# A change to a kernel

A Trainium2 kernel in Tile for eight cores. Each change is traced through the code before it is run; then its result is given, and at the end why.

## The inputs

From the reference program:

~~~python
kernel_name = 'mk_adj_preln_d1_adj_r2_b7f4cd'
_drawn_inputs = setup_float32
def setup_float32(seed: int=0):
    np.random.seed(seed)
    _w = jnp.asarray
    def _rec_inputs():
        import jax
        import jax.numpy as jnp
        _gk = jax.random.key(0)
        x = -0.0005207 + 1.001 * jax.random.normal(jax.random.fold_in(_gk, 1), (4096, 128), jnp.float32)
        _a = jax.random.bernoulli(jax.random.fold_in(_gk, 2), 0.00195312, (4096, 4096))
        _a = jnp.logical_or(_a, jnp.swapaxes(_a, -1, -2))
        _a = jnp.logical_or(_a, jnp.eye(4096, dtype=bool))
        _af = _a.astype(jnp.float32)
        adj = _af
        return (x, adj)
    x, adj = _rec_inputs()
    def _L0_gnn_setup():
        import jax, jax.numpy as jnp
        import numpy as np
        N = 4096
        EMB = 128
        EDGE_P = 0.004
        LN_EPS = 1e-05
        def _layernorm(h, g, b):
            mu = jnp.mean(h, axis=-1, keepdims=True)
            var = jnp.mean(jnp.square(h - mu), axis=-1, keepdims=True)
            return (h - mu) * jax.lax.rsqrt(var + LN_EPS) * g + b
        key = jax.random.key(0)
        ks = jax.random.split(key, 10)
        x = jax.random.normal(ks[0], (N, EMB), dtype=jnp.float32)
        adj = (jax.random.uniform(ks[1], (N, N)) < EDGE_P).astype(jnp.float32)
        adj = jnp.fill_diagonal(adj, 1.0, inplace=False)
        s = 1.0 / np.sqrt(EMB)
        W1 = jax.random.normal(ks[2], (EMB, EMB), dtype=jnp.float32) * s
        b1 = jax.random.normal(ks[3], (EMB,), dtype=jnp.float32) * s
        W2 = jax.random.normal(ks[4], (EMB, EMB), dtype=jnp.float32) * s
        b2 = jax.random.normal(ks[5], (EMB,), dtype=jnp.float32) * s
        W3 = jax.random.normal(ks[6], (EMB, EMB), dtype=jnp.float32) * s
        b3 = jax.random.normal(ks[7], (EMB,), dtype=jnp.float32) * s
        ones = jnp.ones((EMB,), jnp.float32)
        zeros = jnp.zeros((EMB,), jnp.float32)
        return {'x': x, 'adj': adj, 'W1': W1, 'b1': b1, 'W2': W2, 'b2': b2, 'W3': W3, 'b3': b3, 'g1': ones, 'be1': zeros, 'g2': ones, 'be2': zeros, 'g3': ones, 'be3': zeros}
    _L0_gnn_all = _L0_gnn_setup()
    _L0_gnn_in = {k: v for k, v in _L0_gnn_all.items() if k in ('W1', 'b1', 'W2', 'b2', 'W3', 'b3', 'g1', 'be1', 'g2', 'be2', 'g3', 'be3')}
    del _L0_gnn_all
    return {'x': x, 'adj': adj, 'L0_gnn_W1': _L0_gnn_in['W1'], 'L0_gnn_b1': _L0_gnn_in['b1'], 'L0_gnn_W2': _L0_gnn_in['W2'], 'L0_gnn_b2': _L0_gnn_in['b2'], 'L0_gnn_W3': _L0_gnn_in['W3'], 'L0_gnn_b3': _L0_gnn_in['b3'], 'L0_gnn_g1': _L0_gnn_in['g1'], 'L0_gnn_be1': _L0_gnn_in['be1'], 'L0_gnn_g2': _L0_gnn_in['g2'], 'L0_gnn_be2': _L0_gnn_in['be2'], 'L0_gnn_g3': _L0_gnn_in['g3'], 'L0_gnn_be3': _L0_gnn_in['be3']}
def setup_float32(seed=0):
    import zlib
    import numpy as np
    out = dict(_drawn_inputs(seed))
    spreads = {'L0_gnn_g1': (1.0, 0.2),
     'L0_gnn_be1': (0.0, 0.1),
     'L0_gnn_g2': (1.0, 0.2),
     'L0_gnn_be2': (0.0, 0.1),
     'L0_gnn_g3': (1.0, 0.2),
     'L0_gnn_be3': (0.0, 0.1)}
    factors = {}
    for name, (base, spread) in spreads.items():
        noise = np.random.default_rng([zlib.crc32(name.encode()), seed]).standard_normal(out[name].shape)
        drawn = base * np.exp(spread * noise) if base else spread * noise
        out[name] = jnp.asarray(drawn.astype(out[name].dtype))
    for name, factor in factors.items():
        out[name] = (out[name] * factor).astype(out[name].dtype)
    return out
def setup_inputs():
    return {k: jnp.asarray(v).astype(jnp.bfloat16) for k, v in setup_float32(0).items()}
~~~

## The kernel

This version passes the check below.

~~~python
import concourse.bass as bass
import concourse.tile as tile
from concourse import mybir
F32 = mybir.dt.float32
BF16 = mybir.dt.bfloat16
ALU = mybir.AluOpType
ACTF = mybir.ActivationFunctionType
R = 8
NB = 4
E = 128
EPS = 1e-5
GROUPS = [list(range(8))]
BUFS = 7
DEG = {5: 0, 8: 1, 12: 2}
RSUM_DVE = (6, 7, 9, 11, 15)
RSUM_ACT = (12,)
ACT_EVAC = (0, 2, 4, 6, 8, 10, 12, 14)
EARLY = {11: (0, 0), 12: (1, 0), 13: (2, 0)}
ENGINES = {mybir.EngineType.PE, mybir.EngineType.DVE, mybir.EngineType.Activation, mybir.EngineType.Pool,
           mybir.EngineType.SP}
CORES = ("core_a", "core_b", "hbm")
def input_shard_spec():
    return {"x": (CORES, None), "adj": (CORES, None)}
def kernel(tc, ins, outs):
    nc = tc.nc
    P = "L0_gnn_"
    ins = {k: (v[:] if len(v.shape) == 1 else v[:, :]) for k, v in ins.items()}
    out = outs[0][:, :]
    adj_v = ins["adj"].rearrange("(b p) c -> b p c", b=NB)
    x_v = ins["x"].rearrange("(b p) e -> p b e", b=NB)
    with tc.sbuf_pool(name="sb", bufs=1) as sb, \
         tc.sbuf_pool(name="adjp", bufs=BUFS) as adjp, \
         tc.psum_pool(name="pst", bufs=3) as pst, \
         tc.psum_pool(name="psa", bufs=1) as psa, \
         tc.psum_pool(name="psm", bufs=1) as psm:
        def S(shape, dt, name):
            return sb.tile(shape, dt, name=name)
        adj_sb = [None] * 16
        junk = S([128, 1024], BF16, "junk")
        junka = S([128, 1024], BF16, "junka")
        part = S([128, 16], F32, "part")
        x_sb = S([128, NB, E], BF16, "x_sb")
        W = [S([128, E], BF16, f"w{l}") for l in range(3)]
        bb = [S([128, E], BF16, f"bb{l}") for l in range(3)]
        gcol = [S([128, 1], BF16, f"gc{l}") for l in range(2)]
        bcol = [S([128, 1], BF16, f"bc{l}") for l in range(2)]
        grow = [S([128, E], BF16, f"gr{l}") for l in range(3)]
        brow = [S([128, E], BF16, f"br{l}") for l in range(3)]
        def row(name):
            return ins[P + name].unsqueeze(0).to_broadcast([128, E])
        def col(name):
            return ins[P + name].unsqueeze(1)
        recv = [[S([128, R, E], BF16, f"rv{l}_{b}") for b in range(NB)] for l in range(3)]
        fin = [S([64, R, 2, E], BF16, f"fin{b}") for b in range(NB)]
        shared = [t[:] for r_ in recv for t in r_] + [t[:] for t in fin]
        ov = out.rearrange("(r b p q) e -> b p r q e", r=R, b=NB, q=2)
        adjT = [S([128, R * NB, 128], BF16, f"adjT{b}") for b in range(NB)]
        deg4, sqd4, dinv4, epsd4, epsdd4 = [S([128, NB], F32, n) for n in ("deg", "sqd", "dinv", "epsd", "epsdd")]
        deg, sqd, dinv, epsd, epsd2 = [[t[:, b:b + 1] for b in range(NB)] for t in (deg4, sqd4, dinv4, epsd4, epsdd4)]
        res = [None] * NB
        bd = [[None] * NB, [None] * NB]
        bed = [[None] * NB, [None] * NB]
        xo = [None] * NB
        Wf, bf = [None, None], [None, None]
        def lhs(a, r, b):
            return adjT[a][:, NB * r + b, :]
        with tc.collective(replica_groups=GROUPS, shared_outs=shared, sems=17) as cc, \
             tc.manual_schedule(engines=ENGINES):
            def exchange(dst, src, k):
                inc = cc.remote_dma_broadcast_einops(
                    dst, src, remote_sem=cc.sems[k], repeat="R p f -> S p R f")
                cc.wait_inc(cc.sems[k], inc, acquire=[dst])
            wz = S([128, 512], BF16, "wz")
            nc.vector.memset(wz[:], 0.0)
            wp = psa.tile([128, 512], F32, name="wp", tag="acc2")
            def warm_pe(n):
                for _ in range(n):
                    nc.tensor.matmul(wp[:], lhsT=wz[:, :128], rhs=wz[:], start=True, stop=True)
            idb = S([128, 128], BF16, "idb")
            nc.gpsimd.memset(idb[:], 0.0)
            nc.gpsimd.affine_select(out=idb[:], in_=idb[:], compare_op=ALU.not_equal, fill=1.0,
                                    base=0, pattern=[[-1, 128]], channel_multiplier=1)
            b1r = S([128, E], BF16, "b1r")
            nc.gpsimd.memset(b1r[:], 0.0)
            oner = S([128, 128], BF16, "oner")
            nc.gpsimd.memset(oner[:], 1.0)
            ones = S([128, 1], BF16, "ones")
            nc.vector.memset(ones[:], 1.0)
            epsc = S([128, 1], F32, "epsc")
            nc.vector.memset(epsc[:], EPS)
            def load(k):
                adj_sb[k] = adjp.tile([128, 1024], BF16, name="adj", tag="adj")
                nc.sync.dma_start(out=adj_sb[k][:], in_=adj_v[k // 4, :, k % 4 * 1024:(k % 4 + 1) * 1024])
            def late_loads():
                for l in range(2):
                    nc.sync.dma_start(out=W[l + 1][:], in_=ins[P + f"W{l+2}"])
                    nc.sync.dma_start(out=gcol[l][:], in_=col(f"g{l+1}"))
                    nc.sync.dma_start(out=bcol[l][:], in_=col(f"be{l+1}"))
                    nc.sync.dma_start(out=bb[l + 1][:], in_=row(f"b{l+2}"))
                for l in range(3):
                    nc.sync.dma_start(out=grow[l][:], in_=row(f"g{l+1}"))
                    nc.sync.dma_start(out=brow[l][:], in_=row(f"be{l+1}"))
            warm = S([128, 1], F32, "warm")
            nc.scalar.activation(warm[:], epsc[:], ACTF.Sqrt)
            h0 = S([128, NB, E], BF16, "h0")
            h0t = S([128, NB, 128], BF16, "h0t")
            st0 = S([128, NB, 6], F32, "st0")
            mv0 = S([128, NB, 2], F32, "mv0")
            rs0 = S([128, NB], F32, "rs0")
            nm0 = S([128, 1], F32, "nm0")
            def l0_stats():
                for b in range(NB):
                    nc.vector.bn_stats(st0[:, b, :], x_sb[:, b, :])
                for b in range(NB):
                    nc.vector.bn_aggr(mv0[:, b, :], st0[:, b, :])
            def l0_sqrt():
                nc.scalar.activation(rs0[:], mv0[:, :, 1], ACTF.Sqrt, bias=epsc[:])
            def l0_norm():
                nc.vector.reciprocal(rs0[:], rs0[:])
                nc.vector.scalar_tensor_tensor(nm0[:], mv0[:, 3, 0:1], -1.0, rs0[:, 3:4], op0=ALU.mult, op1=ALU.mult)
                for b in range(3):
                    eng = nc.vector if b < 2 else nc.gpsimd
                    eng.tensor_scalar(h0[:, b, :], x_sb[:, b, :], mv0[:, b, 0:1], rs0[:, b:b + 1],
                                      op0=ALU.subtract, op1=ALU.mult)
            def l0_norm3():
                nc.scalar.activation(h0[:, 3, :], x_sb[:, 3, :], ACTF.Identity, bias=nm0[:], scale=rs0[:, 3:4])
            def l0_t():
                pt = psa.tile([128, NB, 128], BF16, name="l0t", tag="acc0")
                for b in range(NB):
                    nc.tensor.transpose(pt[:, b, :], h0[:, b, :], idb[:])
                nc.vector.tensor_scalar(h0t[:], pt[:], 0.0, None, op0=ALU.max)
            h1 = [None] * NB
            def l0_mm():
                pm = psa.tile([128, NB, E], F32, name="l0m", tag="acc3")
                for b in range(NB):
                    nc.tensor.matmul(pm[:, b, :], lhsT=oner[:], rhs=b1r[:], start=True, stop=False)
                    nc.tensor.matmul(pm[:, b, :], lhsT=h0t[:, b, :], rhs=W[0][:], start=False, stop=True)
                    h1[b] = pm[:, b, :]
            cen = S([128, 128], BF16, "cen")
            G, bcb = [None, None], [None, None]
            def fold_prep(l):
                gcf = S([128, 1], F32, f"gcf{l}")
                nc.vector.tensor_copy(gcf[:], gcol[l][:])
                bcb[l] = S([128, 128], BF16, f"bcb{l}")
                nc.vector.tensor_copy(bcb[l][:], bcol[l][:].to_broadcast([128, 128]))
                G[l] = S([128, E], BF16, f"G{l}")
                nc.vector.tensor_scalar(G[l][:], W[l + 1][:], gcf[:], None, op0=ALU.mult)
            def fold(l):
                pm = pst.tile([128, 2, E], F32, name="pmf", tag="u")
                nc.tensor.matmul(pm[:, 0, :], lhsT=cen[:], rhs=G[l][:], start=True, stop=True)
                nc.tensor.matmul(pm[:, 1, :], lhsT=bcb[l][:], rhs=W[l + 1][:], start=True, stop=True)
                Wf[l] = S([128, E], BF16, f"wf{l}")
                nc.scalar.copy(Wf[l][:], pm[:, 0, :])
                bf[l] = S([128, E], F32, f"bf{l}")
                nc.vector.tensor_tensor(bf[l][:], pm[:, 1, :], bb[l + 1][:], op=ALU.add)
            def mk_bd(l, b):
                bd[l][b] = S([128, E], F32, f"bd{l}_{b}")
                nc.gpsimd.tensor_scalar(bd[l][b][:], bf[l][:], dinv[b], None, op0=ALU.mult)
            def mk_bed(l, b):
                bed[l][b] = S([128, E], F32, f"bed{l}_{b}")
                nc.gpsimd.tensor_scalar(bed[l][b][:], brow[l][:], sqd[b], None, op0=ALU.mult)
            def mk_xo(b):
                xo[b] = S([128, E], F32, f"xo{b}")
                nc.gpsimd.tensor_tensor(xo[b][:], x_sb[:, b, :], brow[2][:], op=ALU.add)
            def rsum_dve(k):
                nc.vector.tensor_scalar(junk[:], adj_sb[k][:], 1.0, 0.0, op0=ALU.mult, op1=ALU.add,
                                        accum_out=part[:, k:k + 1])
            def trans(k):
                b, c = divmod(k, 4)
                pt = pst.tile([128, 8, 128], BF16, name="ptr", tag="u")
                for g in range(8):
                    nc.tensor.transpose(pt[:, g, :], adj_sb[k][:, 128 * g:128 * g + 128], idb[:])
                dst = adjT[b][:, 8 * c:8 * c + 8, :]
                if k in ACT_EVAC:
                    nc.scalar.copy(dst, pt[:])
                else:
                    nc.vector.tensor_copy(dst, pt[:])
                if k in (7, 9, 11):
                    rsum_dve(k)
                if k in RSUM_ACT:
                    nc.scalar.activation(junka[:], adj_sb[k][:], ACTF.Copy, accum_out=part[:, k:k + 1])
            pr = psm.tile([128, NB], F32, name="pr")
            on_pe = [k for k in range(16) if k not in RSUM_DVE + RSUM_ACT]
            def rows(k):
                if k not in on_pe:
                    return
                b, c = divmod(k, 4)
                mine = [j for j in on_pe if j // 4 == b]
                for g in range(8 * c, 8 * c + 8):
                    nc.tensor.matmul(pr[:, b:b + 1], lhsT=adjT[b][:, g, :], rhs=ones[:],
                                     start=(k == mine[0] and g == 8 * c), stop=(k == mine[-1] and g == 8 * c + 7))
            def degree(b):
                ks = range(4 * b, 4 * b + 4)
                if all(k in on_pe for k in ks):
                    nc.vector.tensor_copy(deg[b], pr[:, b:b + 1])
                elif not any(k in on_pe for k in ks):
                    nc.vector.tensor_reduce(deg[b], part[:, 4 * b:4 * b + 4], axis=mybir.AxisListType.X, op=ALU.add)
                else:
                    d = [part[:, k:k + 1] for k in ks if k not in on_pe]
                    if len(d) == 1:
                        nc.vector.tensor_tensor(deg[b], pr[:, b:b + 1], d[0], op=ALU.add)
                    else:
                        if len(d) == 3:
                            nc.vector.tensor_tensor(d[0], d[0], d[2], op=ALU.add)
                        nc.vector.scalar_tensor_tensor(deg[b], pr[:, b:b + 1], d[0], d[1], op0=ALU.add, op1=ALU.add)
                nc.scalar.activation(sqd[b], deg[b], ACTF.Sqrt)
            def send0(b):
                nc.vector.reciprocal(dinv[b], sqd[b])
                hs = S([128, E], BF16, f"hs0_{b}")
                nc.vector.tensor_scalar(hs[:], h1[b], dinv[b], None, op0=ALU.mult)
                exchange(recv[0][b][:], hs[:], b)
            def make_layer(l):
                acc = [None] * NB
                def agg(a, b, rs=range(R)):
                    if b == 0 and rs[0] == 0:
                        acc[a] = psa.tile([128, E], F32, name=f"acc{a}", tag=f"acc{a}")
                    for r in rs:
                        nc.tensor.matmul(acc[a][:], lhsT=lhs(a, r, b), rhs=recv[l][b][:, r, :],
                                         start=(b == 0 and r == 0), stop=(b == NB - 1 and r == R - 1))
                return acc, agg
            warm_pe(6)
            nc.gpsimd.tensor_scalar(cen[:], idb[:], 1.0 / E, None, op0=ALU.subtract)
            for k in range(BUFS):
                load(k)
                if k == 1:
                    nc.sync.dma_start(out=x_sb[:], in_=x_v)
                elif k == 4:
                    nc.sync.dma_start(out=W[0][:], in_=ins[P + "W1"])
                    nc.sync.dma_start(out=b1r[0:1, :], in_=ins[P + "b1"].unsqueeze(0))
            l0_stats()
            def mk_res0(b):
                res[b] = S([128, E], F32, f"res0_{b}")
                nc.scalar.mul(res[b][:], h1[b], sqd[b])
            for k in range(16):
                if k == 15:
                    rsum_dve(15)
                trans(k)
                if k == 0:
                    l0_sqrt()
                elif k == 1:
                    l0_norm()
                elif k == 2:
                    l0_norm3()
                if k >= 2:
                    rows(k - 2)
                if k == 4:
                    l0_t()
                elif k == 5:
                    l0_mm()
                if k + BUFS - 2 < 16 and k >= 2:
                    load(k + BUFS - 2)
                if k in DEG:
                    degree(DEG[k])
                if k - 1 in DEG:
                    send0(DEG[k - 1])
                if k == 6:
                    rsum_dve(6)
                if k == 11:
                    acc, agg = make_layer(0)
                if k in EARLY:
                    agg(*EARLY[k])
            late_loads()
            agg(0, 1)
            rows(14)
            degree(3)
            send0(3)
            for b in (3, 0, 1, 2):
                mk_res0(b)
            agg(1, 1)
            agg(2, 1)
            fold_prep(0)
            fold_prep(1)
            agg(0, 2)
            agg(1, 2)
            fold(0)
            fold(1)
            nc.vector.tensor_scalar(epsd4[:], deg4[:], EPS, None, op0=ALU.mult)
            nc.vector.tensor_tensor(epsdd4[:], deg4[:], epsd4[:], op=ALU.mult)
            agg(3, 0)
            def epi_y(l, a, acc):
                y[a] = S([128, E], F32 if l == 2 else BF16, f"y{l}_{a}")
                nc.vector.scalar_tensor_tensor(y[a][:], acc[a][:], 0.0, res[a][:], op0=ALU.max, op1=ALU.add)
            def epi_stats(l, a):
                st = S([128, 6], F32, f"st{l+1}_{a}")
                mv[a] = S([128, 2], F32, f"mv{l+1}_{a}")
                rp[a] = S([128, 1], F32, f"rp{l}_{a}")
                nc.vector.bn_stats(st[:], y[a][:])
                return lambda: nc.vector.bn_aggr(mv[a][:], st[:])
            def epi_t(l, a):
                yt[a] = S([128, 128], BF16, f"yt{l}_{a}")
                pt = pst.tile([128, 128], BF16, name="pt", tag="u")
                nc.tensor.transpose(pt[:], y[a][:], idb[:])
                nc.scalar.copy(yt[a][:], pt[:])
                nc.scalar.activation(rp[a][:], mv[a][:, 1:2], ACTF.Sqrt, bias=epsd2[a], scale=deg[a])
            def epi_rcp(a):
                nc.vector.reciprocal(rp[a][:], rp[a][:])
            def epi_mm(l, a):
                pm = pst.tile([128, E], F32, name="pm", tag="u")
                nc.tensor.matmul(pm[:], lhsT=yt[a][:], rhs=Wf[l][:], start=True, stop=True)
                hs = S([128, E], BF16, f"hs{l+1}_{a}")
                nc.vector.scalar_tensor_tensor(hs[:], pm[:], rp[a][:], bd[l][a][:], op0=ALU.mult, op1=ALU.add)
                exchange(recv[l + 1][a][:], hs[:], (l + 1) * NB + a)
            def epi_res(l, a):
                ds = S([128, 1], F32, f"ds{l}_{a}")
                nc.vector.tensor_scalar(ds[:], deg[a], rp[a][:], None, op0=ALU.mult)
                nm = S([128, 1], F32, f"nm{l}_{a}")
                nc.vector.tensor_scalar(nm[:], mv[a][:, 0:1], ds[:], -1.0, op0=ALU.mult, op1=ALU.mult)
                u = S([128, E], F32, f"u{l}_{a}")
                nc.scalar.activation(u[:], y[a][:], ACTF.Identity, bias=nm[:], scale=ds[:])
                t = S([128, E], F32, f"t{l}_{a}")
                nc.gpsimd.tensor_tensor(t[:], u[:], grow[l][:], op=ALU.mult)
                res[a] = S([128, E], F32, f"res{l+1}_{a}")
                nc.gpsimd.tensor_tensor(res[a][:], t[:], bed[l][a][:], op=ALU.add)
            def out_sqrt(a):
                nc.scalar.activation(rp[a][:], mv[a][:, 1:2], ACTF.Sqrt, bias=epsd[a])
            t2 = [S([128, E], F32, f"t2_{a}") for a in range(NB)]
            def out_t(a):
                nc.vector.scalar_tensor_tensor(t2[a][:], y[a][:], mv[a][:, 0:1], grow[2][:],
                                               op0=ALU.subtract, op1=ALU.mult)
            def out_o(a):
                o = S([128, E], BF16, f"o_{a}")
                nc.vector.scalar_tensor_tensor(o[:], t2[a][:], rp[a][:], xo[a][:], op0=ALU.mult, op1=ALU.add)
                n = 2 if a == NB - 1 else 1
                w = 64 // n
                for h in range(n):
                    k = 3 * NB + a + h
                    dst = fin[a][w * h:w * h + w, :, :, :]
                    inc = 0
                    for q in range(2):
                        inc += cc.remote_dma_broadcast_einops(
                            dst[:, :, q, :], o[2 * w * h + q:2 * w * (h + 1):2, :],
                            remote_sem=cc.sems[k], repeat="R p f -> S p R f")
                    cc.wait_inc(cc.sems[k], inc, acquire=[dst])
                    nc.sync.dma_start(out=ov[a, w * h:w * h + w], in_=dst)
            y, mv, rp, yt = [None] * NB, [None] * NB, [None] * NB, [None] * NB
            EXTRA = {1: (3, 1), 2: (2, 2), 3: (3, 2)}
            for l in range(2):
                if l:
                    acc, agg = make_layer(l)
                    for b in (0, 1):
                        for a in range(NB):
                            agg(a, b)
                            if b == 0:
                                if a == 0:
                                    epi_t(0, NB - 1)
                                elif a == 1:
                                    epi_rcp(NB - 1)
                                    epi_mm(0, NB - 1)
                            if b == 1:
                                epi_res(l - 1, a)
                if l == 0:
                    for b in range(NB):
                        mk_bd(0, b)
                for b in range(NB):
                    mk_bed(l, b)
                for a in range(NB):
                    if l:
                        agg(a, 2)
                    elif a:
                        agg(*EXTRA[a])
                    if a:
                        epi_t(l, a - 1)
                    agg(a, 3)
                    epi_y(l, a, acc)
                    if a:
                        epi_rcp(a - 1)
                    aggr = epi_stats(l, a)
                    if a:
                        epi_mm(l, a - 1)
                    aggr()
                for b in range(NB):
                    if l == 0:
                        mk_bd(1, b)
                    else:
                        mk_xo(b)
            acc, agg = make_layer(2)
            agg(0, 0)
            epi_t(1, NB - 1)
            agg(1, 0)
            epi_rcp(NB - 1)
            epi_mm(1, NB - 1)
            for a in range(NB):
                epi_res(1, a)
            agg(0, 1)
            agg(1, 1)
            agg(2, 0, range(3))
            agg(0, 2)
            agg(1, 2)
            agg(0, 3)
            epi_y(2, 0, acc)
            g0 = epi_stats(2, 0)
            agg(1, 3)
            g0()
            out_sqrt(0)
            epi_y(2, 1, acc)
            out_t(0)
            epi_rcp(0)
            g1 = epi_stats(2, 1)
            out_o(0)
            g1()
            out_sqrt(1)
            out_t(1)
            epi_rcp(1)
            out_o(1)
            for a in (2, 3):
                for b in range(NB):
                    agg(a, b, range(3 if a == 2 and b == 0 else 0, R))
                epi_y(2, a, acc)
                epi_stats(2, a)()
                out_sqrt(a)
                out_t(a)
                epi_rcp(a)
                out_o(a)
~~~

## The check

Each version is built for the chip and then run in the instruction-level simulator with its race detector on. The run must end, and the outputs must be finite and agree with the reference within bounds. A version can fail by a data race, a semaphore race, a deadlock, NaN or inf, wrong values, a read of memory that it has not written, or a refusal by the build. The simulator fills memory that was never written with NaN and refuses most reads of bytes that still belong to an earlier tile. Tile gives a tile its slot at its first write; tiles of one tag take their slots in the order in which the code first writes them, while other ready work may be reordered; a deadlock over slots is found when the kernel is built.

## Change 1, to the kernel above

~~~diff
--- before.py
+++ after.py
@@ -10,12 +10,10 @@
 E = 128
 EPS = 1e-5
 GROUPS = [list(range(8))]
-BUFS = 7
-DEG = {5: 0, 8: 1, 12: 2}
-RSUM_DVE = (6, 7, 9, 11, 15)
-RSUM_ACT = (12,)
+RSUM_DVE = (7, 10, 11, 15)
+RSUM_ACT = (6, 14)
 ACT_EVAC = (0, 2, 4, 6, 8, 10, 12, 14)
-EARLY = {11: (0, 0), 12: (1, 0), 13: (2, 0)}
+EARLY = {8: ((0, 0), (1, 0)), 9: ((2, 0),), 11: ((0, 1),), 12: ((1, 1),), 13: ((2, 1),)}
 ENGINES = {mybir.EngineType.PE, mybir.EngineType.DVE, mybir.EngineType.Activation, mybir.EngineType.Pool,
            mybir.EngineType.SP}
 CORES = ("core_a", "core_b", "hbm")
@@ -29,7 +27,7 @@
     adj_v = ins["adj"].rearrange("(b p) c -> b p c", b=NB)
     x_v = ins["x"].rearrange("(b p) e -> p b e", b=NB)
     with tc.sbuf_pool(name="sb", bufs=1) as sb, \
-         tc.sbuf_pool(name="adjp", bufs=BUFS) as adjp, \
+         tc.sbuf_pool(name="adjp", bufs=16) as adjp, \
          tc.psum_pool(name="pst", bufs=3) as pst, \
          tc.psum_pool(name="psa", bufs=1) as psa, \
          tc.psum_pool(name="psm", bufs=1) as psm:
@@ -76,21 +74,28 @@
             def warm_pe(n):
                 for _ in range(n):
                     nc.tensor.matmul(wp[:], lhsT=wz[:, :128], rhs=wz[:], start=True, stop=True)
+            b1r = S([128, E], BF16, "b1r")
+            nc.gpsimd.memset(b1r[:], 0.0)
             idb = S([128, 128], BF16, "idb")
             nc.gpsimd.memset(idb[:], 0.0)
             nc.gpsimd.affine_select(out=idb[:], in_=idb[:], compare_op=ALU.not_equal, fill=1.0,
                                     base=0, pattern=[[-1, 128]], channel_multiplier=1)
-            b1r = S([128, E], BF16, "b1r")
-            nc.gpsimd.memset(b1r[:], 0.0)
             oner = S([128, 128], BF16, "oner")
             nc.gpsimd.memset(oner[:], 1.0)
             ones = S([128, 1], BF16, "ones")
             nc.vector.memset(ones[:], 1.0)
+            mhalf = S([128, 1], F32, "mhalf")
+            nc.vector.memset(mhalf[:], -0.5)
             epsc = S([128, 1], F32, "epsc")
             nc.vector.memset(epsc[:], EPS)
+            loads = [None] * 16
             def load(k):
                 adj_sb[k] = adjp.tile([128, 1024], BF16, name="adj", tag="adj")
-                nc.sync.dma_start(out=adj_sb[k][:], in_=adj_v[k // 4, :, k % 4 * 1024:(k % 4 + 1) * 1024])
+                loads[k] = nc.sync.dma_start(out=adj_sb[k][:], in_=adj_v[k // 4, :, k % 4 * 1024:(k % 4 + 1) * 1024])
+                if 5 <= k <= 14:
+                    tc.add_manual_dep(loads[k].ins, loads[k - 4].ins.name,
+                                      mybir.DependencyInfo(mybir.DependencyClass.Sync, mybir.DependencyReason.DATA),
+                                      reason="short load queue")
             def late_loads():
                 for l in range(2):
                     nc.sync.dma_start(out=W[l + 1][:], in_=ins[P + f"W{l+2}"])
@@ -100,6 +105,9 @@
                 for l in range(3):
                     nc.sync.dma_start(out=grow[l][:], in_=row(f"g{l+1}"))
                     nc.sync.dma_start(out=brow[l][:], in_=row(f"be{l+1}"))
+            nc.sync.dma_start(out=x_sb[:], in_=x_v)
+            nc.scalar.dma_start(out=W[0][:], in_=ins[P + "W1"])
+            nc.scalar.dma_start(out=b1r[0:1, :], in_=ins[P + "b1"].unsqueeze(0))
             warm = S([128, 1], F32, "warm")
             nc.scalar.activation(warm[:], epsc[:], ACTF.Sqrt)
             h0 = S([128, NB, E], BF16, "h0")
@@ -113,16 +121,13 @@
                     nc.vector.bn_stats(st0[:, b, :], x_sb[:, b, :])
                 for b in range(NB):
                     nc.vector.bn_aggr(mv0[:, b, :], st0[:, b, :])
-            def l0_sqrt():
+            def l0_norm():
                 nc.scalar.activation(rs0[:], mv0[:, :, 1], ACTF.Sqrt, bias=epsc[:])
-            def l0_norm():
                 nc.vector.reciprocal(rs0[:], rs0[:])
                 nc.vector.scalar_tensor_tensor(nm0[:], mv0[:, 3, 0:1], -1.0, rs0[:, 3:4], op0=ALU.mult, op1=ALU.mult)
                 for b in range(3):
-                    eng = nc.vector if b < 2 else nc.gpsimd
-                    eng.tensor_scalar(h0[:, b, :], x_sb[:, b, :], mv0[:, b, 0:1], rs0[:, b:b + 1],
-                                      op0=ALU.subtract, op1=ALU.mult)
-            def l0_norm3():
+                    nc.vector.tensor_scalar(h0[:, b, :], x_sb[:, b, :], mv0[:, b, 0:1], rs0[:, b:b + 1],
+                                            op0=ALU.subtract, op1=ALU.mult)
                 nc.scalar.activation(h0[:, 3, :], x_sb[:, 3, :], ACTF.Identity, bias=nm0[:], scale=rs0[:, 3:4])
             def l0_t():
                 pt = psa.tile([128, NB, 128], BF16, name="l0t", tag="acc0")
@@ -171,14 +176,14 @@
                 for g in range(8):
                     nc.tensor.transpose(pt[:, g, :], adj_sb[k][:, 128 * g:128 * g + 128], idb[:])
                 dst = adjT[b][:, 8 * c:8 * c + 8, :]
+                if k in RSUM_ACT:
+                    nc.scalar.activation(junka[:], adj_sb[k][:], ACTF.Copy, accum_out=part[:, k:k + 1])
                 if k in ACT_EVAC:
                     nc.scalar.copy(dst, pt[:])
+                elif k < 15:
+                    nc.vector.tensor_copy(dst, pt[:])
                 else:
-                    nc.vector.tensor_copy(dst, pt[:])
-                if k in (7, 9, 11):
-                    rsum_dve(k)
-                if k in RSUM_ACT:
-                    nc.scalar.activation(junka[:], adj_sb[k][:], ACTF.Copy, accum_out=part[:, k:k + 1])
+                    return lambda: nc.vector.tensor_copy(dst, pt[:])
             pr = psm.tile([128, NB], F32, name="pr")
             on_pe = [k for k in range(16) if k not in RSUM_DVE + RSUM_ACT]
             def rows(k):
@@ -189,23 +194,13 @@
                 for g in range(8 * c, 8 * c + 8):
                     nc.tensor.matmul(pr[:, b:b + 1], lhsT=adjT[b][:, g, :], rhs=ones[:],
                                      start=(k == mine[0] and g == 8 * c), stop=(k == mine[-1] and g == 8 * c + 7))
-            def degree(b):
-                ks = range(4 * b, 4 * b + 4)
-                if all(k in on_pe for k in ks):
+            def send0(b):
+                d = [part[:, k:k + 1] for k in range(4 * b, 4 * b + 4) if k not in on_pe]
+                if d:
+                    nc.vector.scalar_tensor_tensor(deg[b], pr[:, b:b + 1], d[0], d[1], op0=ALU.add, op1=ALU.add)
+                else:
                     nc.vector.tensor_copy(deg[b], pr[:, b:b + 1])
-                elif not any(k in on_pe for k in ks):
-                    nc.vector.tensor_reduce(deg[b], part[:, 4 * b:4 * b + 4], axis=mybir.AxisListType.X, op=ALU.add)
-                else:
-                    d = [part[:, k:k + 1] for k in ks if k not in on_pe]
-                    if len(d) == 1:
-                        nc.vector.tensor_tensor(deg[b], pr[:, b:b + 1], d[0], op=ALU.add)
-                    else:
-                        if len(d) == 3:
-                            nc.vector.tensor_tensor(d[0], d[0], d[2], op=ALU.add)
-                        nc.vector.scalar_tensor_tensor(deg[b], pr[:, b:b + 1], d[0], d[1], op0=ALU.add, op1=ALU.add)
-                nc.scalar.activation(sqd[b], deg[b], ACTF.Sqrt)
-            def send0(b):
-                nc.vector.reciprocal(dinv[b], sqd[b])
+                nc.gpsimd.tensor_tensor(dinv[b], deg[b], mhalf[:], op=ALU.pow)
                 hs = S([128, E], BF16, f"hs0_{b}")
                 nc.vector.tensor_scalar(hs[:], h1[b], dinv[b], None, op0=ALU.mult)
                 exchange(recv[0][b][:], hs[:], b)
@@ -218,60 +213,61 @@
                         nc.tensor.matmul(acc[a][:], lhsT=lhs(a, r, b), rhs=recv[l][b][:, r, :],
                                          start=(b == 0 and r == 0), stop=(b == NB - 1 and r == R - 1))
                 return acc, agg
-            warm_pe(6)
+            warm_pe(7)
             nc.gpsimd.tensor_scalar(cen[:], idb[:], 1.0 / E, None, op0=ALU.subtract)
-            for k in range(BUFS):
+            for k in range(16):
                 load(k)
+            late_loads()
+            l0_stats()
+            l0_norm()
+            acc, agg = make_layer(0)
+            def early(k):
+                for u in EARLY.get(k, ()):
+                    agg(*u)
+            for k in range(16):
+                if k == 11:
+                    rsum_dve(k)
+                if k == 15:
+                    rows(13)
+                    rsum_dve(15)
+                evac15 = trans(k)
+                if k == 10:
+                    rsum_dve(10)
                 if k == 1:
-                    nc.sync.dma_start(out=x_sb[:], in_=x_v)
+                    l0_t()
+                elif k == 2:
+                    rows(0)
+                elif k == 3:
+                    rows(1)
+                    l0_mm()
                 elif k == 4:
-                    nc.sync.dma_start(out=W[0][:], in_=ins[P + "W1"])
-                    nc.sync.dma_start(out=b1r[0:1, :], in_=ins[P + "b1"].unsqueeze(0))
-            l0_stats()
-            def mk_res0(b):
+                    rows(2)
+                    rows(3)
+                    send0(0)
+                elif k == 6:
+                    rows(4)
+                    rows(5)
+                    rsum_dve(7)
+                    send0(1)
+                elif k == 10:
+                    rows(8)
+                    rows(9)
+                elif k == 11:
+                    send0(2)
+                elif k == 14:
+                    rows(12)
+                early(k)
+            send0(3)
+            evac15()
+            nc.scalar.activation(sqd4[:], deg4[:], ACTF.Sqrt)
+            for b in (3, 0, 1, 2):
                 res[b] = S([128, E], F32, f"res0_{b}")
                 nc.scalar.mul(res[b][:], h1[b], sqd[b])
-            for k in range(16):
-                if k == 15:
-                    rsum_dve(15)
-                trans(k)
-                if k == 0:
-                    l0_sqrt()
-                elif k == 1:
-                    l0_norm()
-                elif k == 2:
-                    l0_norm3()
-                if k >= 2:
-                    rows(k - 2)
-                if k == 4:
-                    l0_t()
-                elif k == 5:
-                    l0_mm()
-                if k + BUFS - 2 < 16 and k >= 2:
-                    load(k + BUFS - 2)
-                if k in DEG:
-                    degree(DEG[k])
-                if k - 1 in DEG:
-                    send0(DEG[k - 1])
-                if k == 6:
-                    rsum_dve(6)
-                if k == 11:
-                    acc, agg = make_layer(0)
-                if k in EARLY:
-                    agg(*EARLY[k])
-            late_loads()
-            agg(0, 1)
-            rows(14)
-            degree(3)
-            send0(3)
-            for b in (3, 0, 1, 2):
-                mk_res0(b)
-            agg(1, 1)
-            agg(2, 1)
+            agg(0, 2)
+            agg(1, 2)
+            agg(2, 2)
             fold_prep(0)
             fold_prep(1)
-            agg(0, 2)
-            agg(1, 2)
             fold(0)
             fold(1)
             nc.vector.tensor_scalar(epsd4[:], deg4[:], EPS, None, op0=ALU.mult)
@@ -333,7 +329,7 @@
                     cc.wait_inc(cc.sems[k], inc, acquire=[dst])
                     nc.sync.dma_start(out=ov[a, w * h:w * h + w], in_=dst)
             y, mv, rp, yt = [None] * NB, [None] * NB, [None] * NB, [None] * NB
-            EXTRA = {1: (3, 1), 2: (2, 2), 3: (3, 2)}
+            EXTRA = {1: (3, 1), 2: (3, 2)}
             for l in range(2):
                 if l:
                     acc, agg = make_layer(l)
@@ -356,7 +352,7 @@
                 for a in range(NB):
                     if l:
                         agg(a, 2)
-                    elif a:
+                    elif a in EXTRA:
                         agg(*EXTRA[a])
                     if a:
                         epi_t(l, a - 1)
~~~

### Trace

1. Hunks in order.
- Constants: `BUFS` and `DEG` go. `RSUM_DVE = (7, 10, 11, 15)`, `RSUM_ACT = (6, 14)`, and `EARLY` now holds tuples of `(a, b)` from trip 8 on.
- Pool `adjp`: 7 to 16 slots of tag `adj`.
- Setup: `b1r` memset moves ahead of `idb`; new `mhalf`; `load` gains manual dependencies on `loads[k - 4]`.
- DMAs: `x_sb` is issued first on sync; `W[0]` and `b1r[0:1]` go on the scalar queue.
- `l0_norm` absorbs the sqrt and the block 3 normalisation, and block 2 moves from Pool to Vector.
- `trans`: the ACT row sum precedes the evacuation, and trip 15 returns its evacuation as a lambda.
- `degree` merges into `send0`; `dinv` comes from a Pool `pow`.
- Main loop rewritten; `sqd4` is computed once, after `send0(3)`.
- `EXTRA` loses `(2, 2)` and moves `(3, 2)` to `a == 2`.

2. Space: one `adj` tile is 1024 × 2 = 2048 bytes per partition, so the pool grows from 14 to 32 KiB. The large others are `adjT` 4 × 8192 = 32 KiB, `recv` 12 × 2048 = 24 KiB and `fin` 4 × 4096 = 16 KiB. With the small tiles, this is far below the roughly 208 KiB that the Trainium skill's page "SBUF — State Buffer" gives as usable. PSUM keeps 3 banks for `u`, 4 for `acc0` to `acc3` and 1 for `pr`: 8 banks.

3. Can the load queue block itself? Loads 0 to 4 have no manual edge; `load(5)` names load 1, and `load(14)` names load 10. Each edge runs from the later load to an earlier one on the same queue, and 16 slots mean no load waits for a release. `late_loads()` follows `load(15)` and needs no compute. There is no cycle.

4. New operands and early layer-0 inputs. `b1r` is zeroed by `nc.gpsimd.memset(b1r[:], 0.0)` before the row DMA is written, so Tile orders the two writes. `mhalf` is [128,1] F32, set to -0.5 before any `send0`. `nc.gpsimd.tensor_tensor(dinv[b], deg[b], mhalf[:], op=ALU.pow)` has only SBUF operands; on whether Pool takes `pow` the Trainium skill does not say. Degrees are at least 1 because of the identity in the adjacency, so the power is finite. In `l0_norm`, `rs0` is written by the sqrt, then by the reciprocal, before its uses.

5. Degree sums: `on_pe` is 0, 1, 2, 3, 4, 5, 8, 9, 12, 13. `rows` calls come on trip 2 (0), 3 (1), 4 (2, 3), 6 (4, 5), 10 (8, 9), 14 (12) and 15 (13), so every member appears. Block 0 takes the copy branch; blocks 1, 2 and 3 each have exactly two parts: (6, 7), (10, 11), (14, 15). `part` 6 is written in `trans(6)` and `part` 7 by `rsum_dve(7)`, ahead of `send0(1)`; 10 and 11 precede `send0(2)`; 14 and 15 precede `send0(3)`. The `pr` groups share a bank, but block 0 ends with `rows(3)` before `rows(4)` opens block 1, so each start flag clears only bits of finished groups, in line with the zero-region rule of "PSUM — Partial Sum Buffer". This closes.

6. Slots of the shared PSUM tags. `acc0`: `l0t` is read by the `h0t` instruction on trip 1, long before `agg(0, 0)` on trip 8. `acc2`: `wp` is finished after the warm-up matmuls. `acc3`: `l0m` lives until the `res` multiplications after `send0(3)`; `agg(3, 0)` is written after those. None of the readers of `l0m` needs `acc3` of layer 0, so no slot cycle appears.

7. Do the early aggregations have their stationary operand? `lhs(a, r, b)` is `adjT[a][:, NB * r + b, :]`, and r runs 0 to 7, so `agg(a, 0)` reads chunks 0, 4, ..., 28 of `adjT[a]`. `trans(k)` uses `b, c = divmod(k, 4)` and writes chunks 8c to 8c+7 of `adjT[b]`. A full `adjT[a]` therefore needs trips 4a to 4a+3.
- Trip 8: `agg(0, 0)` needs trips 0 to 3 and `agg(1, 0)` trips 4 to 7. Both are written.
- Trip 9: `EARLY` gives `(2, 0)`, and `early(k)` runs at the end of the trip. `adjT[2]` needs trips 8 to 11, but only `trans(8)` (chunks 0 to 7) and `trans(9)` (chunks 8 to 15) have been written.
- For r = 4 to 7, the matmuls read chunks 16, 20, 24 and 28. Chunks 16 to 23 come from `trans(10)`, 24 to 31 from `trans(11)`, both later in the code.

8. Could something order or fill those chunks anyway? `adjT` has no memset, and each `adjT{b}` is a separate tile of the one-slot `sb` pool. Tile builds dependencies from accesses in code order: when the read at trip 9 is traced, no write of chunks 16 to 28 exists. The later copies from trips 10 and 11 become writes after a read, which wait for the matmuls rather than feed them. The accesses are thus ordered in the wrong direction, so this is no unordered race. The previous table had `13: (2, 0)`, after `trans(11)`; that margin is gone.

9. Remaining early units: `(0, 1)` on trip 11 and `(1, 1)` on 12 read complete `adjT[0]` and `adjT[1]`; `(2, 1)` on 13 follows `trans(11)`. `(0, 2)`, `(1, 2)` and `(2, 2)` come after the loop. Row 3 runs `(3, 0)`, `(3, 1)`, `(3, 2)`, `(3, 3)`, with `evac15()` written before all of them. `sqd4` precedes both `mk_bed` and the `res` multiplications. Exchanges keep their semaphore indices 0 to 16. Nothing else fails.

10. Weighing: the read on trip 9 happens on every schedule and every core, since the bytes of chunks 16, 20, 24 and 28 have no writer ahead of it. Ignored, it would put NaN into `acc[2]` and onward; met first is the matmul's read of unwritten SBUF. The uncertain `pow` ranks below it. The forecast is a failure by a read of memory never written, with NaN as the downstream form of the same fault.

Verdict before the run: it reads memory that it has not written, or goes out of bounds (chance of passing: 3 in 100).

### Result

The version read memory that it had not written, or went out of bounds.

~~~text
concourse.bass_interp.WorkerFailure: Worker process crashed during simulation: 1 (exit code 1), 2 (exit code 1), 4 (exit code 1), 5 (exit code 1), 6 (exit code 1), 7 (exit code 1), 8 (exit code 1)
Worker 1 raised RuntimeError: Attempt to read data for sbuf tensor adjT2_147 (id: 43) accessed memory that's uninitialized
(The other workers' errors are in this exception's `raised`, and on stderr.)
~~~

## Trying a fix

Step 7 found this. The message's adjT2 is `adjT[2]`, read on worker 1 by `agg(2, 0)` from the `EARLY` entry for trip 9. A repair must place that unit after `trans(11)` and before `(2, 1)`; trip 11 is the first such place.

~~~diff
--- before.py
+++ after.py
@@ -14,5 +14,5 @@
 RSUM_ACT = (6, 14)
 ACT_EVAC = (0, 2, 4, 6, 8, 10, 12, 14)
-EARLY = {8: ((0, 0), (1, 0)), 9: ((2, 0),), 11: ((0, 1),), 12: ((1, 1),), 13: ((2, 1),)}
+EARLY = {8: ((0, 0), (1, 0)), 11: ((0, 1), (2, 0)), 12: ((1, 1),), 13: ((2, 1),)}
 ENGINES = {mybir.EngineType.PE, mybir.EngineType.DVE, mybir.EngineType.Activation, mybir.EngineType.Pool,
            mybir.EngineType.SP}
~~~

`early(11)` runs after `trans(11)`, so chunks 0 to 31 of `adjT[2]` are written before `agg(2, 0)` reads them. That unit still opens `acc[2]` before `(2, 1)` on trip 13 and needs only the exchange of `send0(0)`. No tile or semaphore count changes. The crash lay past `agg(0, 0)`, so the Pool `pow` had likely already run; a later fault hidden by the crash is the remaining risk. Chance of passing: 91 in 100.

The patched version passed the check.

The patched version passed in the build and the simulator, and it was not run on a chip. The patch cures the fault: `agg(2, 0)` now follows `trans(11)` in code order. It gives up only the early place of that one unit, which the change had put on trip 9; the other early units, the load edges and the new row sums stay. No other printed place shows the same slip.

## Why change 1 failed

The rule that decides the case comes from the kernel's code: `agg(a, b)` strides over chunks from all four column groups of `adjT[a]`, so trips 4a to 4a+3 have to be written before it. Before the change, `13: (2, 0)` kept that unit behind the last of them.

A chip would be harmed too (not run): it would multiply leftover SBUF bytes into `acc[2]`.

The trace in hindsight. The forecast before the first run was right, and step 7 decided it. The message names neither the chunk nor the matmul, but `agg(2, 0)` is the only read of that tensor placed ahead of the writes of chunks that it reads; `rows(8)` and `rows(9)` on trip 10 also come before `trans(11)`, but read only chunks 0 to 15, which `trans(8)` and `trans(9)` have written.

The pass of the patched version settles the doubt left in step 4 about `pow` on Pool, for the build and simulator only, since that line is unchanged there. It also bears out the closings of steps 2, 3, 5 and 6 on space, load edges, degree sums and PSUM slots, as far as the check goes.

To carry over. When an aggregation is moved earlier in an unrolled loop, list every chunk its stationary operand strides over and confirm that the trip writing the last of them comes earlier in code order.
